# A change to a kernel

A Trainium2 kernel in raw Bass. Each change is traced through the code before it is run; then its result is given, and at the end why.

## The inputs

From the reference program:

~~~python
kernel_name = 'mk_rec_standalone_d1_rec_r8_f56a24'
_drawn_inputs = setup_inputs
def setup_inputs(seed: int=0):
    np.random.seed(seed)
    _w = jnp.asarray
    def _rec_inputs():
        import jax
        import jax.numpy as jnp
        _rk = jax.random.key(seed)
        r_users = jax.random.randint(jax.random.fold_in(_rk, 1), (1024,), 19, 49991, jnp.int32)
        return r_users
    r_users = _rec_inputs()
    def _L0_rec_setup():
        import jax, jax.numpy as jnp
        import numpy as np
        NUM_USERS = 6250
        NUM_ITEMS = 12500
        N_NODES = NUM_USERS + NUM_ITEMS
        NNZ = 250000
        LATENT = 64
        MINI = 16
        N_LAYERS = 3
        BATCH = 1024
        def _propagate(all_emb, rows, cols, vals):
            acc = all_emb
            x = all_emb
            for _ in range(N_LAYERS):
                x = jax.ops.segment_sum(vals[:, None] * x[cols], rows, num_segments=N_NODES)
                acc = acc + x
            return acc / (N_LAYERS + 1)
        def _upsample_nearest(x):
            idx = jnp.arange(LATENT) * MINI // LATENT
            return x[:, idx]
        key = jax.random.key(seed)
        ks = jax.random.split(key, 10)
        return {'emb_user': 0.1 * jax.random.normal(ks[0], (NUM_USERS, LATENT), jnp.float32), 'emb_item': 0.1 * jax.random.normal(ks[1], (NUM_ITEMS, LATENT), jnp.float32), 'bias_user': jnp.zeros((NUM_USERS, 1), jnp.float32), 'bias_item': jnp.zeros((NUM_ITEMS, 1), jnp.float32), 'mm_emb_user': 0.1 * jax.random.normal(ks[2], (NUM_USERS, MINI), jnp.float32), 'mm_emb_item': 0.1 * jax.random.normal(ks[3], (NUM_ITEMS, MINI), jnp.float32), 'graph_vals': jax.random.uniform(ks[4], (NNZ,), jnp.float32) / 32.0, 'users': jax.random.randint(ks[5], (BATCH,), 0, NUM_USERS, jnp.int32), 'graph_rows': jax.random.randint(ks[6], (NNZ,), 0, N_NODES, jnp.int32), 'graph_cols': jax.random.randint(ks[7], (NNZ,), 0, N_NODES, jnp.int32)}
    _L0_rec_all = _L0_rec_setup()
    _L0_rec_in = {k: v for k, v in _L0_rec_all.items() if k in ('emb_user', 'emb_item', 'bias_user', 'bias_item', 'mm_emb_user', 'mm_emb_item', 'graph_vals', 'graph_rows', 'graph_cols')}
    del _L0_rec_all
    return {'r_users': r_users, 'L0_rec_emb_user': _L0_rec_in['emb_user'], 'L0_rec_emb_item': _L0_rec_in['emb_item'], 'L0_rec_bias_user': _L0_rec_in['bias_user'], 'L0_rec_bias_item': _L0_rec_in['bias_item'], 'L0_rec_mm_emb_user': _L0_rec_in['mm_emb_user'], 'L0_rec_mm_emb_item': _L0_rec_in['mm_emb_item'], 'L0_rec_graph_vals': _L0_rec_in['graph_vals'], 'L0_rec_graph_rows': _L0_rec_in['graph_rows'], 'L0_rec_graph_cols': _L0_rec_in['graph_cols']}
def setup_inputs(seed=0):
    import zlib
    import numpy as np
    out = dict(_drawn_inputs(seed))
    spreads = {'L0_rec_bias_user': (0.0, 0.44), 'L0_rec_bias_item': (0.0, 0.1)}
    factors = {'L0_rec_emb_user': 8.0,
     'L0_rec_emb_item': 8.0,
     'L0_rec_mm_emb_user': 8.0,
     'L0_rec_mm_emb_item': 8.0,
     'L0_rec_graph_vals': 8.0}
    for name, (base, spread) in spreads.items():
        noise = np.random.default_rng([zlib.crc32(name.encode()), seed]).standard_normal(out[name].shape)
        drawn = base * np.exp(spread * noise) if base else spread * noise
        out[name] = jnp.asarray(drawn.astype(out[name].dtype))
    for name, factor in factors.items():
        out[name] = (out[name] * factor).astype(out[name].dtype)
    return out
~~~

## The kernel

This version passes the check below. Parts that the changes do not touch are left out, as marked.

~~~python
import itertools
from contextlib import ExitStack
import concourse.bass as bass
from concourse import mybir
FP32 = mybir.dt.float32
BF16 = mybir.dt.bfloat16
I32 = mybir.dt.int32
U16 = mybir.dt.uint16
U8 = mybir.dt.uint8
ALU = mybir.AluOpType
ACT = mybir.ActivationFunctionType
AX = mybir.AxisListType
P = 128
USERS, ITEMS, F, MINI = 6250, 12500, 64, 16
NODES = USERS + ITEMS
NNZ = 250000
BATCH = 1024
LAYERS = 3
TILES = -(-NODES // P)
LOG_N = 18
WIDE = (1 << LOG_N) // P
LOG_WIDE = LOG_N - 7
T = 1960
LAST_E = NNZ - (P - 1) * T
EVEN_P = (P - 1) // 16 * 16
FILL_ROW = 255 * P
LIFT = 24
SENTINEL = -float(1 << 100)
SUPERS = -(-TILES // 2)
BLOCK = 4
CHUNK = P * BLOCK
RUNS = TILES + 2
PAD = BLOCK - 1
PER_SUPER = PAD * (RUNS - 1) + CHUNK - 1
REAL = -(-(NNZ + SUPERS * PER_SUPER) // CHUNK)
DUMMIES = REAL * CHUNK - NNZ
EXTRA = DUMMIES - SUPERS * PER_SUPER
NEVER = 1.0e6
HALF = 64
ROWS_M = 3 * HALF
MWIDE = 16 * ROWS_M
CHUNKS_M = 4 * ROWS_M
SKIP = CHUNKS_M - REAL
CH0 = SKIP // 4 * 4
CHUNKS = CHUNKS_M - CH0
BODIES = CHUNKS // 16
REST = CHUNKS - BODIES * 16
HALVES = 2 * BODIES + 1
HALF_LOADS = [HALVES, HALVES - 1]
SENT_ROWS = [16 * (8 * BODIES + REST), 16 * 8 * BODIES]
DUOS = CHUNKS // 2
P0 = CH0 // 4
B_FIRST = (2 * HALF * 1024 - DUMMIES) // WIDE
B_EDGE = 2 * HALF * 1024 - DUMMIES - B_FIRST * WIDE
B_LEN = (HALF - B_FIRST) * WIDE
assert CH0 % 4 == 0 and REST == 4 and 0 < B_EDGE < WIDE
PIECE_P = [(P0, HALF, HALF + P0), (HALF, 2 * HALF, 0), (2 * HALF, ROWS_M, 2 * HALF)]
UB = 64
MOST_BLOCKS = (NNZ + SUPERS * (PAD * TILES + PAD)) // BLOCK
UNITS = -(-(MOST_BLOCKS + TILES * UB) // UB)
IU = 8
ITERS = -(-UNITS // IU)
ITERS += ITERS % 2
GOTS = 4
LOADS = [-(-(ITERS - g) // GOTS) for g in range(GOTS)]
UNITS = ITERS * IU
assert (ITERS - 2) % GOTS == 0
UCOLS = -(-UNITS // P)
POSTS = UNITS * UB
PARTS = 3
ROW = PARTS * BLOCK * F // 2 + BLOCK // 2
HROW = ROW // 2
assert POSTS % P == 0 and (POSTS // P) % 4 == 0
HG = 14
PAIRS = HG // 2
HIST = T // HG
assert HIST * HG == T and HIST % 2 == 0
VALUES = TILES + 1
PASSES = [(k, [j for j in range(k - 1, -1, -1) if j >= 7] if k > LOG_WIDE else [],
           [j for j in range(k - 1, -1, -1) if j < 7 or k <= LOG_WIDE]) for k in range(1, LOG_N + 1)]
PLACE_ONE = {9: 0, 10: 1, 0: 2, 1: 3, 2: 4, 3: 5, 4: 6, 5: 7, 6: 8, 7: 9, 8: 10}
PLACE_TWO = {16: 0, 17: 1, 11: 2, 12: 3, 13: 4, 14: 5, 15: 6, 9: 7, 10: 8, 7: 9, 8: 10}
STEPS, TURN = [], {}
# ... lines 84 to 89 left out
SORT_STEPS = len(STEPS)
TURNED = [sum(t <= n for t in TURN) for n in range(SORT_STEPS + 1)]
AT = [(n + TURNED[n]) % 2 for n in range(SORT_STEPS + 1)]
OWN_MASK = [t + 1 for t in TURN]
SUBS = [n - sum(m < n for m in OWN_MASK) for n in range(SORT_STEPS + 1)]
WITHIN = {2: 0, 3: 1, 4: 2, 5: 3, 6: 4, 7: 5, 8: 6, 0: 7, 1: 8}
UTILES = -(-USERS // P)
U_LANES = USERS - (UTILES - 1) * P
I_FIRST = UTILES * P - USERS
I_TILES = (NODES // P) - UTILES
I_LAST = NODES - (NODES // P) * P
SIDE = ITEMS // 2
SIDE_TILES = [(USERS + a * SIDE) // P for a in range(2)]
SIDE_LANES = [USERS + a * SIDE - t * P for a, t in enumerate(SIDE_TILES)]
SIDE_TURNS = SIDE_TILES[1] - SIDE_TILES[0] + 1
GROUPS = [(q, min(q + 4, SIDE_TURNS)) for q in range(0, SIDE_TURNS, 4)]
PIECES = [(0, 24), (24, SIDE_TURNS)]
TOT_DONE = 1 + 2 * len(PIECES)
assert SIDE_TILES[1] + SIDE_TURNS == TILES
SPLIT = 21
SPLITS = TILES // SPLIT
assert SPLITS * SPLIT == TILES
SCRATCH = 2 * SPLIT * F
XT = PARTS * F
NB = 500
MT = BATCH // P
RATINGS = [(c, min(NB, SIDE - c)) for c in range(0, SIDE, NB)]
def build(nc, users, emb_u, emb_i, bias_u, bias_i, mm_u, mm_i, vals, rows, cols, out):
    lanes_d = nc.dram_tensor("lanes_d", [1, CHUNKS_M * CHUNK], BF16)
    dummies_d = nc.dram_tensor("dummies_d", [1, B_LEN], I32)
    runs_d = nc.dram_tensor("runs_d", [1, CHUNKS_M * P], BF16)
    posts = nc.dram_tensor("posts", [POSTS + CHUNKS * P, ROW], FP32)
    unit_map = nc.dram_tensor("unit_map", [P, UCOLS], I32)
    user_rows = nc.dram_tensor("user_rows", [P * UTILES, F], FP32)
    out_v = out.rearrange("(p m) (a n) -> p m a n", m=MT, a=2)
    posts_flat = posts.rearrange("r w -> (r w)")
    with ExitStack() as ctx:
        def sb(name, shape, dt):
            return ctx.enter_context(nc.sbuf_tensor(name, shape, dt))
        def sem(name):
            return ctx.enter_context(nc.semaphore(name))
# ... lines 131 to 133 left out
        ring = sb("ring", [P, 10400], FP32)
# ... lines 135 to 157 left out
        def table(a, n, rows_=SUPERS):
            return total[0:rows_, a:a + n]
        W = RUNS + 1
# ... lines 161 to 173 left out
        lanes_b = total[:, MWIDE:MWIDE + MWIDE // 2].bitcast(BF16)
        bits_r = total[:, 2 * MWIDE:2 * MWIDE + MWIDE // BLOCK].bitcast(I32).rearrange("p (c l) -> p c l", l=P)
        runs_b = total[:, 4608:4608 + MWIDE // BLOCK // 2].bitcast(BF16)
        vals_m = sb("vals_m", [P, CHUNKS, BLOCK], FP32)
        signs = vals_m[:, 0:7 * P // BLOCK, :].rearrange("p c b -> p (c b)")
        diagonals = vals_m[:, 7 * P // BLOCK:14 * P // BLOCK, :].rearrange("p c b -> p (c b)")
        lanes_m = sb("lanes_m", [P, CHUNKS, BLOCK], BF16)
        dest_m = sb("dest_m", [P, CHUNKS], I32)
        dparts = sb("dparts", [P, SUPERS, 2, PARTS], BF16)
# ... lines 183 to 190 left out
        halves_m = ring[:, 4096:4096 + 16 * ROW].bitcast(BF16).rearrange("p (q w) -> p q w", w=2 * HROW)
        msg_parts = halves_m[:, :, 0:2 * PARTS * F].rearrange("p q (x w) -> p x q w", x=PARTS)
        msg_lanes = halves_m[:, :, 2 * PARTS * F:2 * HROW]
        vring = ring[:, 10272:10336].rearrange("p (h e) -> p h e", h=2)
        dring = ring[:, 10336:10352].bitcast(I32).rearrange("p (h e) -> p h e", h=2)
        found = ring[:, 10352:10368].rearrange("p (h e) -> p h e", h=2)
        scaled = [new[:, s * 512:(s + 1) * 512] for s in range(2)]
        scaled_high = [scaled[s].bitcast(BF16).rearrange("p (q w t) -> p q w t", w=2 * F, t=2)[:, :, :, 1] for s in range(2)]
        scaled_byte = [[scaled[s].bitcast(U8).rearrange("p (e t) -> p e t", t=4)[:, :, t] for t in (1, 0)] for s in range(2)]
        digits = [new[:, 1024 + s * 512:1536 + s * 512].bitcast(BF16).rearrange("p (k e) -> p k e", k=2) for s in range(2)]
        power = [new[:, 2048 + s * 256:2304 + s * 256].bitcast(BF16) for s in range(2)]
        runs_r = new[:, SCRATCH:SCRATCH + 512].bitcast(BF16)
        rhot = new[:, SCRATCH + 512:SCRATCH + 1536].bitcast(BF16).rearrange("p (k e) -> p k e", k=2)
        super_f = ring[0:1, 8960:8960 + CHUNKS]
        order_i = ring[:, 8304:8304 + CHUNKS].bitcast(I32)
        rest = [ring[:, s * SPLIT * F:(s + 1) * SPLIT * F].rearrange("p (t f) -> p t f", f=F) for s in range(2)]
        got = [of[:, s * IU * HROW:(s + 1) * IU * HROW].rearrange("p (u w) -> p u w", w=HROW) for of in (ring, store) for s in range(2)]
        got_parts = [got[s].rearrange("p u w -> p (u w)").bitcast(BF16).rearrange("p (u w) -> p u w", u=IU) for s in range(GOTS)]
        lanes_t = [got_parts[s][:, :, 2 * PARTS * F:2 * HROW] for s in range(GOTS)]
        lanes_c = [ring[:, 5136 + s * 8:5144 + s * 8].bitcast(BF16).rearrange("p (u e) -> p u e", e=2) for s in range(GOTS)]
        spread = [ring[:, 3088 + s * 1024:4112 + s * 1024].bitcast(BF16).rearrange("p (u l e) -> p u l e", u=IU, e=2) for s in range(2)]
        rated = new[:, 0:MT * 2 * NB].rearrange("p (m a n) -> p m a n", m=MT, a=2)
        sides = ring[:, 0:SIDE_TURNS * 2 * F].rearrange("p (q a f) -> p q a f", a=2, f=F)
        user_sums = ring[:, 6400:6400 + UTILES * F]
        ustage = ring[:, 6400:7424].rearrange("p (m o f) -> p m o f", m=MT, o=2)
        who_emb = ring[:, 9600:10112].rearrange("p (m f) -> p m f", f=F)
        items_t = store[:, 0:SIDE]
        users_t = store[:, SIDE:SIDE + MT * P]
        item_bias = [store[:, (TILES + 1) * XT // 2 - SIDE:(TILES + 1) * XT // 2], total[:, TILES * F - SIDE:TILES * F]]
        iota_i = sb("iota_i", [P, RUNS], I32)
        iota_r = sb("iota_r", [P, RUNS], FP32)
# ... lines 222 to 226 left out
        earlier = sb("earlier", [P, SUPERS], FP32)
        ones_f = sb("ones_f", [P, P], FP32)
        zeros = sb("zeros", [P, RUNS], FP32)
        nothing = sb("nothing", [P, 512], BF16)
# ... lines 231 to 244 left out
        psum = ctx.enter_context(nc.psum_tensor("psum", [P, 8, 512], FP32))
# ... lines 246 to 297 left out
        s_x2 = sem("s_x2")
        s_x3 = sem("s_x3")
        s_taken = sem("s_taken")
        s_clean = sem("s_clean")
        s_idx = [sem(f"s_idx{b}") for b in range(2)]
        s_drow = sem("s_drow")
        s_rhot = sem("s_rhot")
        s_found = sem("s_found")
        s_looked = sem("s_looked")
        s_placing = sem("s_placing")
        s_orders = sem("s_orders")
        s_pace = sem("s_pace")
        s_dvepace = sem("s_dvepace")
        s_sppace = sem("s_sppace")
        s_ringed = sem("s_ringed")
        s_hots = sem("s_hots")
        s_sent = sem("s_sent")
        s_msg = sem("s_msg")
        s_scaled = sem("s_scaled")
        s_high = sem("s_high")
        s_scat = [sem(f"s_scat{h}") for h in range(2)]
        s_got = [sem(f"s_got{s}") for s in range(GOTS)]
        s_spread = sem("s_spread")
        s_laned = sem("s_laned")
        s_digits = sem("s_digits")
        s_power = sem("s_power")
        s_unit = sem("s_unit")
        s_slots = sem("s_slots")
        s_add = sem("s_add")
        s_tot = sem("s_tot")
        s_who = sem("s_who")
        s_whoidx = sem("s_whoidx")
        s_whobias = sem("s_whobias")
        s_urows = sem("s_urows")
        s_uemb = sem("s_uemb")
# ... lines 333 to 342 left out
        def of_side(a, g):
            first, last = GROUPS[g]
            lo = max(first * P, SIDE_LANES[a])
            hi = min(last * P, SIDE_LANES[a] + SIDE)
            return lo - first * P, hi - first * P, lo - SIDE_LANES[a], hi - SIDE_LANES[a]
        def copy_side(engine_copy, a, g):
            lo, hi, to, end = of_side(a, g)
            rows_a = slice(a * F, (a + 1) * F)
            return engine_copy(items_t[rows_a, to:end], psum[rows_a, g % 4, lo:hi])
        def pair(of, bit, way):
            at = (PLACE_ONE if way == 1 else PLACE_TWO)[bit]
            v = of[:, 0:WIDE].rearrange("p (a w c) -> p a w c", w=2, c=1 << at)
            return [v[:, :, 0, :]], [v[:, :, 1, :]]
        def bank_of(of, b):
            return of[:, b * 512:(b + 1) * 512].rearrange("p (i q) -> p i q", q=4)
        def bank_turned(b, way):
            if way == "out":
                return psum[:, 4 + b, :].rearrange("p (i q) -> p i q", q=4)
            return psum[:, 4 + b, :].rearrange("p (q i) -> p i q", q=4)
        def bank_natural(bank):
            return bank.rearrange("p (q m z) -> p q z m", q=4, z=4)
        def merged(of, bit, way):
            if way == 2 and bit == 10:
                cuts = ((0, WIDE, WIDE // 2), (WIDE, MWIDE, HALF))
            elif way == 2:
                cuts = ((0, MWIDE, 512 if bit == 9 else 1 << (bit - LOG_WIDE)),)
            else:
                cuts = ((0, MWIDE, 1 << WITHIN[bit]),)
            views = [of[:, a:b].rearrange("p (a w c) -> p a w c", w=2, c=c) for a, b, c in cuts]
            return [v[:, :, 0, :] for v in views], [v[:, :, 1, :] for v in views]
        def group(of, g):
            if g == 2:
                return [of[:, WIDE:MWIDE].rearrange("p (k o s) -> p o k s", o=2, s=HALF)]
            return [of[:, 0:WIDE].rearrange("p (o k s) -> p o k s", o=2, s=P)[:, :, :, g * HALF:(g + 1) * HALF]]
        def by_row(of, p):
            if p == 2 * HALF:
                return of[:, WIDE:MWIDE].rearrange("p (k o s) -> p s o k", o=2, s=HALF)
            s, n = (HALF + P0, HALF - P0) if p == P0 else (0, HALF)
            return of[:, 0:WIDE].rearrange("p (o k s) -> p s o k", o=2, s=P)[:, s:s + n, :, :]
        MSTEPS_HIGH = [16, 15, 14, 13, 12, 11, 10, 9]
        MSTEPS_LOW = [8, 7, 6, 5, 4, 3, 2, 1, 0]
        TURNS = 2 * (LOG_N - LOG_WIDE)
        KEY_SORTED = SORT_STEPS + 4 * TURNS
        KEY_M1 = KEY_SORTED + 6
        KEY_HIGH = KEY_M1 + 2 + len(MSTEPS_HIGH)
        KEY_M2 = KEY_HIGH + 6
        KEY_LOW = KEY_M2 + len(MSTEPS_LOW)
        KEY_M3 = KEY_LOW + 6
        LOAD_HIGH = SORT_STEPS + 2 + len(MSTEPS_HIGH)
        LOAD_LOW = LOAD_HIGH + len(MSTEPS_LOW)
# ... lines 393 to 398 left out
        AT_SORTED = AT[SORT_STEPS]
        MASKS_SORTED = SUBS[SORT_STEPS]
        AT_M1 = 1 - AT_SORTED
        AT_HIGH = (AT_M1 + 1 + len(MSTEPS_HIGH)) % 2
        AT_M2 = 1 - AT_HIGH
        AT_LOW = (AT_M2 + len(MSTEPS_LOW)) % 2
        AT_M3 = 1 - AT_LOW
        AHEADS = SORT_STEPS + 1 + len(MSTEPS_HIGH) + len(MSTEPS_LOW)
        block = ctx.enter_context(nc.Block())
        @block.sync
        def _(sp):
# ... lines 410 to 427 left out
            for a, b in ((0, per // 4), (per // 4, per // 2), (per // 2, 3 * per // 4), (3 * per // 4, per)):
                sp.dma_start(posts_v[:, a:b, :], blank.rearrange("p (o w) -> p o w", o=1).broadcast_to([P, b - a, 4 * ROW])).then_inc(s_zeroed, 16)
            sp.wait_ge(s_uword, 1)
            sp.dma_start(unit_map[:, :], unit_word[:, :]).then_inc(s_umap, 16)
# ... lines 432 to 441 left out
            sp.wait_ge(s_lanes, 1)
            by_row = lanes_d.rearrange("o (p e) -> (o p) e", e=WIDE)
            for a, b, s in ((0, HALF, HALF), (HALF, 2 * HALF, 0)):
                sp.dma_start(by_row[a:b, :], lanes_b[s:s + HALF, 0:WIDE]).then_inc(s_lanesd, 16)
            for h in range(2):
                sp.dma_start(by_row[P:ROWS_M, h * 1024:(h + 1) * 1024], lanes_b[h * HALF:(h + 1) * HALF, WIDE:MWIDE]).then_inc(s_lanesd, 16)
            by_run = runs_d.rearrange("o (p e) -> (o p) e", e=CHUNK)
            for a, b, s in ((0, HALF, HALF), (HALF, 2 * HALF, 0)):
                sp.dma_start(by_run[a:b, :], runs_b[s:s + HALF, 0:CHUNK]).then_inc(s_lanesd, 16)
            for h in range(2):
                sp.dma_start(by_run[P:ROWS_M, h * 256:(h + 1) * 256], runs_b[h * HALF:(h + 1) * HALF, CHUNK:CHUNK + 256]).then_inc(s_lanesd, 16)
            sp.wait_ge(s_lanesd, 128)
            sp.wait_ge(s_decoded, 1)
            for layer in range(LAYERS):
                done = layer * CHUNKS
                sp.wait_ge(s_x3, (layer + 1) * SPLITS)
                if layer == 0:
                    sp.wait_ge(s_taken, SPLITS)
                def lanes(i, h, n):
                    if layer == 0:
                        sp.wait_ge(s_rhot, i * 2 + (h + 1))
                        sp.sem_inc(s_sppace, 1)
                        sp.dma_start(runs_r[:, 0:n * P], runs_d[0:1, bass.ds(i * (16 * P) + (CH0 + h * 8) * P, n * P)].broadcast_to([P, n * P])).then_inc(s_drow, 16)
                    for b in range(n // 4):
                        sp.wait_ge(s_hots, i * 8 + (layer * DUOS + h * 4 + b * 2 + 2))
                        sp.sem_inc(s_sppace, 1)
                        sp.dma_start(idx[b], lanes_d[0:1, bass.ds(i * (16 * CHUNK) + (CH0 + h * 8 + b * 4) * CHUNK, 4 * CHUNK)].broadcast_to([P, 4 * CHUNK])).then_inc(s_idx[b], 16)
                with sp.Fori(0, BODIES) as i:
                    for h in range(2):
                        lanes(i, h, 8)
                lanes(BODIES, 0, REST)
                for h in range(2):
                    sp.wait_ge(s_scat[h], SENT_ROWS[h] * (layer + 1))
                def load(i, g):
                    t = i * GOTS + (layer * ITERS + g)
                    sp.wait_ge(s_unit, t + 1)
                    sp.sem_inc(s_sppace, 1)
                    sp.dma_start(got[g], posts_flat[bass.ds(i * (GOTS * IU * UB * ROW) + g * IU * UB * ROW, IU * UB * ROW)].rearrange(
                        "(u p w) -> p u w", u=IU, w=HROW)).then_inc(s_got[g], 16)
                with sp.Fori(0, ITERS // GOTS) as i:
                    for g in range(GOTS):
                        load(i, g)
                for g in range(ITERS % GOTS):
                    load(ITERS // GOTS, g)
            bias_rows = bias_i.rearrange("(a o n) -> a o n", a=2, o=1)
            sp.dma_start(item_bias[0], bias_rows[0].broadcast_to([P, SIDE])).then_inc(s_bias[0], 16)
            sp.wait_ge(s_tot, 1)
            sp.dma_start(user_rows.rearrange("(p t) f -> p (t f)", p=P), user_sums).then_inc(s_urows, 16)
            sp.wait_ge(s_tot, TOT_DONE)
            sp.dma_start(item_bias[1], bias_rows[1].broadcast_to([P, SIDE])).then_inc(s_bias[1], 16)
            for j, (c, w) in enumerate(RATINGS):
                for m in range(MT):
# ... lines 494 to 498 left out
        def _(act):
# ... lines 500 to 504 left out
            def ahead(n):
                if n:
                    act.wait_ge(s_load, n)
                else:
                    act.wait_ge(s_vals, 48)
                    act.wait_ge(s_blank, 4)
                if TURNED[n]:
                    act.wait_ge(s_lturn, 4 * TURNED[n])
                nc.scalar.activation(loads[1 - AT[n]][:, 0:WIDE], loads[AT[n]][:, 0:WIDE], ACT.Copy).then_inc(s_ahead, 1)
            def mask_of(n):
                act.wait_ge(s_greater, SUBS[n] + 1)
                if n >= 2:
                    act.wait_ge(s_load, n - 1)
                nc.scalar.activation(masks[n % 2].bitcast(FP32), greater[SUBS[n] % 2], ACT.Relu).then_inc(s_mask, 1)
            def bring_keys(n):
                for b in range(2):
                    act.wait_ge(s_turned, 8 * (TURNED[n] - 1) + b + 1)
                    nc.scalar.activation(bank_of(keys[AT[n]], b), bank_turned(b, TURN[n]), ACT.Copy).then_inc(s_key, 1)
            def bring_loads(n):
                act.wait_ge(s_load, n)
                for b in range(4):
                    act.wait_ge(s_turned, 8 * (TURNED[n] - 1) + 4 + b + 1)
                    nc.scalar.activation(bank_of(loads[AT[n]], b), bank_turned(b, TURN[n]), ACT.Copy).then_inc(s_lturn, 1)
            mask_of(0)
            for n in range(SORT_STEPS):
# ... lines 530 to 537 left out
            for b in range(4):
                act.wait_ge(s_turned, TN_M1 + 6 + b + 1)
                nc.scalar.activation(loads[AT_M1][:, b * 512:(b + 1) * 512].rearrange("p (q z m) -> p q z m", q=4, z=4),
                                     bank_natural(psum[:, 6 + b % 2, :]), ACT.Copy).then_inc(s_lturn, 1)
            def ahead_m(n, at):
                act.wait_ge(s_load, n)
                nc.scalar.activation(loads[1 - at], loads[at], ACT.Copy).then_inc(s_ahead, 1)
            act.wait_ge(s_novals, 1)
            act.wait_ge(s_lturn, LT_M1)
# ... lines 547 to 550 left out
            for b in range(6):
                act.wait_ge(s_turned, TN_M2 + 6 + b + 1)
                nc.scalar.activation(loads[AT_M2][:, b * 512:(b + 1) * 512], psum[:, 6 + b % 2, :], ACT.Copy).then_inc(s_lturn, 1)
            act.wait_ge(s_lturn, LT_M2)
            for n in range(len(MSTEPS_LOW)):
                ahead_m(LOAD_HIGH + n, (AT_M2 + n) % 2)
            act.wait_ge(s_load, LOAD_LOW)
            for b in range(6):
                act.wait_ge(s_turned, TN_M3 + 6 + b + 1)
                nc.scalar.activation(loads[AT_M3][:, b * 512:(b + 1) * 512], psum[:, 6 + b % 2, :], ACT.Copy).then_inc(s_lturn, 1)
            act.wait_ge(s_decoded, 1)
            act.wait_ge(s_x0, 1)
            act.wait_ge(s_zeroed, 64)
            def cast_one(layer, q):
                a, b = q * SPLIT, (q + 1) * SPLIT
                nc.scalar.activation(xparts[:, a:b, 0, :], new3[:, a:b, :], ACT.Copy).then_inc(s_x1, 1)
            def cast_two(layer, q):
                a, b = q * SPLIT, (q + 1) * SPLIT
                act.wait_ge(s_xr, layer * SPLITS + q + 1)
                nc.scalar.activation(xparts[:, a:b, 1, :], rest[q % 2], ACT.Copy).then_inc(s_x2, 1)
            for layer in range(LAYERS):
                done = layer * CHUNKS
                if layer:
                    act.wait_ge(s_add, layer * ITERS + 2)
                cast_one(layer, 0)
                for q in range(SPLITS):
                    if q + 1 < SPLITS:
                        cast_one(layer, q + 1)
                    cast_two(layer, q)
                def take_apart(i, pairs):
                    for d in range(pairs):
                        s = d % 2
                        if d % 4 == 0:
                            act.wait_ge(s_ringed, i * 2 + (layer * HALVES + d // 4 + 1))
                        act.wait_ge(s_scaled, i * 8 + (layer * DUOS + d + 5))
                        nc.scalar.activation(msg_parts[:, 0, 4 * d:4 * d + 4, :], scaled_high[s], ACT.Copy).then_inc(s_high, 1)
                        for k, scale in enumerate((2.0 ** -15, 2.0 ** -23)):
                            last = nc.scalar.activation(digits[s][:, k, :], scaled_byte[s][k], ACT.Copy, scale=scale)
                        last.then_inc(s_digits, 1)
                with act.Fori(0, BODIES) as i:
                    take_apart(i, 8)
                take_apart(BODIES, REST // 2)
                def copy_lanes(i, g):
                    act.wait_ge(s_got[g], i * 16 + (layer * LOADS[g] + 1) * 16)
                    nc.scalar.activation(lanes_c[g], lanes_t[g], ACT.Copy).then_inc(s_laned, 1)
                with act.Fori(0, ITERS // GOTS) as i:
                    for g in range(GOTS):
                        copy_lanes(i, g)
                for g in range(ITERS % GOTS):
                    copy_lanes(ITERS // GOTS, g)
            for g in range(len(GROUPS)):
                act.wait_ge(s_turns, g + 1)
                copy_side(lambda to, of: nc.scalar.activation(to, of, ACT.Copy), 0, g).then_inc(s_side[0], 1)
            act.wait_ge(s_uemb, 16 * MT)
            nc.scalar.activation(ustage, who_emb.rearrange("p m (o f) -> p m o f", o=1).broadcast_to([P, MT, 2, F]),
                                 ACT.Copy, scale=1.0 / (LAYERS + 1) ** 2).then_inc(s_ustage, 1)
            act.wait_ge(s_whobias, 16 * MT)
            for j, (c, w) in enumerate(RATINGS):
# ... lines 609 to 613 left out
        def _(pool):
# ... lines 615 to 624 left out
            def greater_of(n):
                k, j, way = STEPS[n]
                low, high = pair(keys[AT[n]], j, way)
                if n:
                    pool.wait_ge(s_key, n + 4 * TURNED[n])
                if j == k - 1 and k <= LOG_WIDE:
                    pool.wait_ge(s_flipped, k)
                if SUBS[n] >= 2:
                    pool.wait_ge(s_mask, SUBS[n] - 1)
                nc.gpsimd.tensor_tensor(greater[SUBS[n] % 2].rearrange("p (a c) -> p a c", c=low[0].shape[2]), low[0], high[0],
                                        ALU.subtract).then_inc(s_greater, 1)
# ... lines 636 to 641 left out
            for layer in range(LAYERS):
                done = layer * CHUNKS
                def scatter(i, chunks):
                    for n in range(chunks):
                        h, c = n // 8, n % 8
                        if n % 2 == 0:
                            pool.wait_ge(s_msg, i * 8 + (layer * DUOS + n // 2 + 1))
                        pool.sem_inc(s_pace, 1)
                        pool.indirect_dma_start(
                            out=posts[:, :], out_offset=bass.IndirectOffsetOnAxis(ap=dring[:, h, c:c + 1], axis=0),
                            in_=msg[:, n, :], in_offset=None).then_inc(s_scat[h], 16)
                with pool.Fori(0, BODIES) as i:
                    scatter(i, 16)
                scatter(BODIES, REST)
                pool.wait_ge(s_taken, (layer + 1) * SPLITS)
                pool.memset(new[:, :], 0.0).then_inc(s_clean, 1)
            pool.wait_ge(s_whoidx, 1)
# ... lines 659 to 668 left out
        def _(dve):
            chain = [0]
            def link(ins):
                chain[0] += 1
                ins.then_inc(s_dve, 1)
                dve.wait_ge(s_dve, chain[0])
# ... lines 675 to 685 left out
            dve.wait_ge(s_const, 9)
            dve.sem_inc(s_blank, 1)
            nc.vector.tensor_copy(lane_f[:, 0:1], lane_i[:, :])
            nc.vector.tensor_copy(iota_r[:, :], iota_i[:, :])
            nc.vector.tensor_copy(iota_l[:, :], iota_i[:, 0:P])
            nc.vector.tensor_copy(value_no[:, :, :], iota_i[:, 0:VALUES].rearrange("p (v o) -> p v o", o=1).broadcast_to([P, VALUES, 2]))
            nc.vector.tensor_scalar(place_i[:, 0:1], lane_i[:, :], 2, None, ALU.logical_shift_right)
            link(nc.vector.tensor_scalar(place_i[:, 1:2], lane_i[:, :], 3, 5, ALU.bitwise_and, ALU.logical_shift_left))
# ... lines 694 to 719 left out
            def hot_group(i, s, first):
                if not first:
                    dve.wait_ge(s_hotused, i * 2 + (s - 1))
                of = [b[:, bass.ds(i * (2 * HG) + s * HG, HG)].rearrange("p (g o c) -> p g o c", o=1, c=2) for b in (col_b, row_b)]
                split = SUPERS * HG
                for x, a, n in ((0, 0, SUPERS), (1, split, VALUES)):
                    last = nc.vector.tensor_tensor(hots[s][:, a:a + n * HG].rearrange("p (g v c) -> p g v c", g=PAIRS, c=2),
                                                   of[x].broadcast_to([P, PAIRS, n, 2]),
                                                   value_no[:, 0:n, :].rearrange("p (o v) c -> p o v c", o=1).broadcast_to([P, PAIRS, n, 2]),
                                                   ALU.is_equal)
                last.then_inc(s_hot, 1)
# ... lines 731 to 751 left out
            small = mini.rearrange("p t (f o) -> p (t f) o", o=1)
            nc.vector.tensor_tensor(new4, new4, small.broadcast_to([P, TILES * MINI, F // MINI]), ALU.add).then_inc(s_x0, 1)
            dve.wait_ge(s_hotused, HIST)
            link(nc.vector.memset(incl, 0.0))
# ... lines 756 to 773 left out
            link(nc.vector.tensor_tensor(taken[:, RUNS:W], taken[:, RUNS:W], late[0:SUPERS, :], ALU.add))
            nc.vector.tensor_scalar(blocks[:, 0:TILES], blocks[:, 0:TILES], 1.0 / BLOCK, None, ALU.mult).then_inc(s_blocks, 1)
            body = PAD * (RUNS - 1)
            nc.vector.tensor_tensor(key_f[:, 0:body].rearrange("p (r e) -> p r e", e=PAD),
# ... lines 778 to 861 left out
            def short_runs(v):
                if len(v.shape) > 3 or v.shape[2] < 512:
                    return v
                if v.shape[1] > 1:
                    return v.rearrange("p a (x c) -> p x a c", c=256)
                return v.rearrange("p a (y x c) -> p x (a y) c", y=2, c=256)
            def follow(aheads, low_v, high_v, low_vto, high_vto, mask):
                dve.wait_ge(s_ahead, aheads)
                for v, to, m in zip(high_v, low_vto, mask):
                    nc.vector.copy_predicated(short_runs(to), short_runs(m), short_runs(v))
                for v, to, m in zip(low_v, high_vto, mask):
                    last = nc.vector.copy_predicated(short_runs(to), short_runs(m), short_runs(v))
                last.then_inc(s_load, 1)
            def mask_at(n):
                return masks[n % 2].rearrange("p (a c) -> p a c", c=pair(keys[0], *STEPS[n][1:])[0][0].shape[2])
# ... lines 877 to 889 left out
            def move_values(n):
# ... lines 891 to 905 left out
                else:
                    m = m.rearrange("p a (o c) -> p a o c", o=1).broadcast_to([P, WIDE // 2 // c, 2, c])
                nc.vector.copy_predicated(to, m, of).then_inc(s_load, 1)
            def bring(n):
                dve.wait_ge(s_greater, SUBS[n])
                for b in range(4) if TURN[n] == "out" else range(2, 4):
                    dve.wait_ge(s_turned, 8 * (TURNED[n] - 1) + b + 1)
                    to = keys[AT[n]][:, b * 512:(b + 1) * 512]
                    if TURN[n] == "out":
                        t = STEPS[n][0] - LOG_WIDE - 1
                        by_q = "p (q i) -> p q i"
                        nc.vector.tensor_tensor(to.rearrange(by_q, q=4), psum[:, 4 + b, :].rearrange(by_q, q=4),
                                                signs[:, t * P:(t + 1) * P].rearrange("p (o i) -> p o i", o=1).broadcast_to([P, 4, P]),
                                                ALU.mult).then_inc(s_key, 1)
                    else:
# ... lines 921 to 935 left out
            for q in range(2):
                last = nc.vector.tensor_copy(b_keys[:, q * 512:(q + 1) * 512].rearrange("p (b l) -> p b l", b=BLOCK),
                                             b_raw[:, q * 512:(q + 1) * 512].rearrange("p (l b) -> p b l", b=BLOCK))
            last.then_inc(s_bkeys, 1)
            dve.wait_ge(s_load, SORT_STEPS)
# ... lines 941 to 961 left out
            def merge(n, j, way, keyed, at):
                low, high = merged(keys[at], j, way)
                at_m = itertools.accumulate([0] + [v.shape[1] * v.shape[2] for v in low])
                mask = [mmasks[n % 2][:, a:a + v.shape[1] * v.shape[2]].rearrange("p (a c) -> p a c", c=v.shape[2])
                        for a, v in zip(at_m, low)]
                compare(n, keyed, low, high, *merged(keys[1 - at], j, way), mask)
                dve.wait_ge(s_mask, n - SORT_STEPS + MASKS_SORTED + 1)
                follow(n, *merged(loads[at], j, way), *merged(loads[1 - at], j, way), mask)
# ... lines 970 to 980 left out
            nc.vector.tensor_copy(lanes_b, bits_m)
            link(nc.vector.tensor_scalar(bits_r, keys[AT_LOW].bitcast(I32).rearrange("p (c b l) -> p c b l", b=BLOCK, l=P)[:, :, 0, :],
                                         15, 255, ALU.logical_shift_right, ALU.bitwise_and))
            nc.vector.tensor_copy(runs_b.rearrange("p (c l) -> p c l", l=P), bits_r).then_inc(s_lanes, 1)
# ... lines 985 to 1000 left out
                firsts = slice(0, 8, 4)
                last = nc.vector.tensor_copy(super_f[:, to].rearrange(of_rows, o=2, k=2), by_row(other_i, p)[0:1, :, :, firsts])
            link(last)
            link(nc.vector.tensor_scalar(super_f, super_f, 1.0, 0.0, ALU.subtract, ALU.max))
            link(nc.vector.tensor_scalar(super_f, super_f, float(SUPERS - 1), None, ALU.min))
            link(nc.vector.tensor_scalar(super_d[:, :], super_f, float(2 * PARTS), None, ALU.mult))
            dve.wait_ge(s_orders, 1)
            nc.vector.tensor_scalar(dest_m[:, :], order_i, lane_f[:, 0:1], None, ALU.add)
            nc.vector.memset(xparts[:, TILES, :, :], 0.0).then_inc(s_decoded, 1)
            dve.wait_ge(s_uoff, 16)
            dve.sem_inc(s_hots, 4)
            dve.sem_inc(s_rhot, 1)
            dve.sem_inc(s_found, 2)
            dve.sem_inc(s_sent, 2)
            dve.sem_inc(s_scaled, 4)
            dve.sem_inc(s_unit, GOTS)
            dve.sem_inc(s_add, 2)
            offs = unit_off[:, :].rearrange("o (i u) -> o i u", u=IU)
            nc.vector.tensor_copy(first_off[:, :].rearrange("o (i u) -> o i u", u=1), offs[:, :, 0:1])
            nc.vector.tensor_tensor(slot_off[:, :].rearrange("o (i u) -> o i u", u=IU), offs,
                                    offs[:, :, 0:1].broadcast_to([1, P * UCOLS // IU, IU]), ALU.subtract).then_inc(s_slots, 1)
            dve.wait_ge(s_slots, 1)
            def keep_rest(layer, q):
                a, b = q * SPLIT, (q + 1) * SPLIT
                dve.wait_ge(s_x1, layer * SPLITS + q + 1)
                if q >= 2:
                    dve.wait_ge(s_x3, layer * SPLITS + q - 1)
                nc.vector.tensor_tensor(rest[q % 2], new3[:, a:b, :], xparts[:, a:b, 0, :], ALU.subtract).then_inc(s_xr, 1)
            def take(layer, q):
                a, b = q * SPLIT, (q + 1) * SPLIT
                if layer == 0:
                    nc.vector.tensor_copy(total3[:, a:b, :], new3[:, a:b, :]).then_inc(s_taken, 1)
                else:
                    nc.vector.tensor_tensor(total3[:, a:b, :], total3[:, a:b, :], new3[:, a:b, :], ALU.add).then_inc(s_taken, 1)
            def third_part(layer, q):
                a, b = q * SPLIT, (q + 1) * SPLIT
                dve.wait_ge(s_x2, layer * SPLITS + q + 1)
                dve.wait_ge(s_xr, layer * SPLITS + q + 1)
                nc.vector.tensor_tensor(xparts[:, a:b, 2, :], rest[q % 2], xparts[:, a:b, 1, :], ALU.subtract).then_inc(s_x3, 1)
            for layer in range(LAYERS):
                done = layer * CHUNKS
                dve.wait_ge(s_lanesd, 128)
                keep_rest(layer, 0)
                for q in range(SPLITS):
                    if q + 1 < SPLITS:
                        keep_rest(layer, q + 1)
                    third_part(layer, q)
                dve.wait_ge(s_x3, (layer + 1) * SPLITS)
                def scale(d):
                    by_edge = "p (e f) -> p e f"
                    nc.vector.tensor_tensor(scaled[d % 2].rearrange(by_edge, f=F), psum[:, d % 4, :].rearrange(by_edge, f=F),
                                            vring[:, d // 4, d % 4 * 8:d % 4 * 8 + 8].rearrange("p (e o) -> p e o", o=1).broadcast_to([P, 8, F]),
                                            ALU.mult).then_inc(s_scaled, 1)
                def low_parts(i, d, at):
                    g = layer * DUOS + at + 1
                    s, q = d % 2, slice(4 * d, 4 * d + 4)
                    dve.wait_ge(s_high, i * 8 + g)
                    nc.vector.tensor_scalar(power[s].bitcast(U16).rearrange("p (q w) -> p q w", q=4), msg_parts[:, 0, q, :].bitcast(U16), 0xFF80, None,
                                            ALU.bitwise_and).then_inc(s_power, 1)
                    dve.wait_ge(s_power, i * 8 + g)
                    dve.wait_ge(s_digits, i * 8 + g)
                    nc.vector.tensor_tensor(msg_parts[:, 1:PARTS, q, :], digits[s].rearrange("p k (q w) -> p k q w", q=4),
                                            power[s].rearrange("p (o q w) -> p o q w", o=1, q=4).broadcast_to([P, 2, 4, 2 * F]),
                                            ALU.mult).then_inc(s_msg, 1)
                def run_hots(landed, looked, n=8):
                    dve.wait_ge(s_drow, landed)
                    if looked is not None:
                        dve.wait_ge(s_looked, looked)
                    for k in range(2):
                        last = nc.vector.tensor_scalar(rhot[:, k, 0:n * P], runs_r[:, 0:n * P], lane_f[:, k:k + 1], None, ALU.is_equal)
                    last.then_inc(s_rhot, 1)
                def place(i, h, n):
                    dve.wait_ge(s_looked, i * 2 + (h + 1))
                    nc.vector.tensor_reduce(found[:, h, 0:n], psum[:, 4 + h, 0:n * PARTS].rearrange("p (c x) -> p c x", x=PARTS),
                                            AX.X, ALU.add).then_inc(s_found, 1)
                    dve.wait_ge(s_found, i * 2 + (h + 3))
                    at = bass.ds(i * 16 + h * 8, n)
                    nc.vector.tensor_tensor(dest_m[:, at], found[:, h, 0:n], dest_m[:, at], ALU.add).then_inc(s_placing, 1)
                def refill(i, h, first, n):
                    if layer == 0:
                        dve.wait_ge(s_placing, i * 2 + (h + 1))
                    if layer or not first:
                        dve.wait_ge(s_scat[h], i * 128 + layer * SENT_ROWS[h])
                    if layer == 0:
                        dve.sem_inc(s_dvepace, 1)
                    at = bass.ds(i * 16 + h * 8, n)
                    nc.vector.tensor_copy(dring[:, h, 0:n], dest_m[:, at])
                    nc.vector.tensor_copy(msg_lanes[:, h * 16:h * 16 + 2 * n, :], lanes_m[:, at, :].rearrange("p s (a e) -> p (s a) e", e=2))
                    nc.vector.tensor_copy(vring[:, h, 0:n * BLOCK].rearrange("p (s e) -> p s e", e=BLOCK), vals_m[:, at, :]).then_inc(s_ringed, 1)
                def send(i, first, final=False, pairs=8):
                    for d in range(pairs):
                        h, j = d // 4, d % 4
                        dve.wait_ge(s_sent, i * 8 + (layer * DUOS + d + 1))
                        if not (first and d < 2):
                            if d % 4 == 2:
                                dve.wait_ge(s_ringed, i * 2 + (layer * HALVES + h + 1))
                            scale((d + 6) % 8)
                        if j % 2 == 0:
                            dve.wait_ge(s_idx[j // 2], i * 32 + (layer * HALF_LOADS[j // 2] + h + 1) * 16)
# ... lines 1100 to 1105 left out
                        if j == 1:
# ... lines 1107 to 1109 left out
                            refill(i, h, first, n)
                        if layer and first and d < SPLITS:
                            take(layer, d)
                        if layer == 0 and j == 2:
                            run_hots(i * 32 + 16 * (h + 2), i * 2 + (h + 1), REST if final and h == 1 else 8)
                if layer == 0:
                    for q in range(SPLITS):
                        take(0, q)
                    run_hots(16, None)
# ... lines 1119 to 1130 left out
                for d in range(2):
                    dve.wait_ge(s_sent, (layer + 1) * DUOS + d + 1)
                    scale(d)
                for d in range(2):
                    low_parts(BODIES, d, d)
                def prepare(i, s, at_g):
                    it = layer * ITERS + s
                    dve.wait_ge(s_laned, i * 2 + (it + 1))
                    for q in range(2):
                        nc.vector.tensor_tensor(spread[s % 2][:, 4 * q:4 * q + 4, :, :],
                                                lanes_c[at_g][:, 4 * q:4 * q + 4, :].rearrange("p u (o e) -> p u o e", o=1).broadcast_to([P, 4, P, 2]),
                                                wide_lane[:, :, :].rearrange("p (o l) e -> p o l e", o=1).broadcast_to([P, 4, P, 2]),
                                                ALU.is_equal).then_inc(s_spread, 1)
                def add(i, s, at_t):
                    it = layer * ITERS + s
                    dve.wait_ge(s_unit, i * 2 + (it + GOTS + 1))
                    dve.wait_ge(s_add, i * 2 + (it + 2))
                    tiles = new[:, bass.ds(at_t, IU * F)]
                    nc.vector.tensor_tensor(tiles, tiles, psum[:, s % 2, :], ALU.add).then_inc(s_add, 1)
                def tiles_at(first, n):
                    return nc.values_load_multi_w_load_instructions(
                        first_off[0:1, bass.ds(first, n)], engines=(mybir.EngineType.DVE,), min_val=0,
                        max_val=(TILES - 1) * F, skip_runtime_bounds_check_because="the chip clamps each to (TILES - 1) * F above")[1]
# ... lines 1154 to 1156 left out
                add(0, 0, tiles_at(0, 1)[0])
                with dve.Fori(0, (ITERS - 2) // GOTS) as i:
                    at_t = tiles_at(i * GOTS + 1, GOTS)
                    for g in range(GOTS):
                        prepare(i * 2, 2 + g, (2 + g) % GOTS)
                        add(i * 2, 1 + g, at_t[g])
                add(ITERS // 2, -1, tiles_at(ITERS - 1, 1)[0])
            dve.wait_ge(s_add, LAYERS * ITERS + 2)
            nc.vector.tensor_tensor(user_sums, total[:, 0:UTILES * F], new[:, 0:UTILES * F], ALU.add).then_inc(s_tot, 1)
            for p, e in PIECES:
# ... lines 1167 to 1187 left out
        def _(pe):
# ... lines 1189 to 1213 left out
                def columns_of(side, b, q):
                    if TURN[n] == "out":
                        return side[:, b * 512:(b + 1) * 512].rearrange("p (i q) -> p q i", q=4)[:, q, :]
                    return side[:, (4 * b + q) * P:(4 * b + q + 1) * P]
# ... lines 1218 to 1232 left out
            def room(b, key_from, keyed, load_from):
                if b >= 2:
                    if b - 2 < keyed:
                        pe.wait_ge(s_key, key_from + b - 1)
                    else:
                        pe.wait_ge(s_lturn, load_from + b - 2 - keyed + 1)
            def flat_turn(of, b, q):
                n = 4 * b + q
                return of[:, n * P:(n + 1) * P]
            def sorted_turn(of, b, q):
                return of[:, 0:WIDE].rearrange("p (l r) -> p r l", r=16)[:, b + 4 * q, :]
# ... lines 1244 to 1277 left out
            for layer in range(LAYERS):
                done = layer * CHUNKS
                if layer:
                    pe.wait_ge(s_add, layer * ITERS + 2)
                else:
                    pe.wait_ge(s_lturn, LT_M3)
                    pe.wait_ge(s_decoded, 1)
                def supers(i, n):
                    return nc.values_load_multi_w_load_instructions(
                        super_d[0:1, bass.ds(i * 16 + n, 4)], engines=(mybir.EngineType.PE,), min_val=0,
                        max_val=(SUPERS - 1) * 2 * PARTS, skip_runtime_bounds_check_because="the chip clamps each above")[1]
                def look_up(i, h, chunks=8):
                    pe.wait_ge(s_rhot, i * 2 + (h + 2))
                    pe.wait_ge(s_found, i * 2 + (h + 1))
                    for m in range(chunks):
                        if m % 4 == 0:
                            at_d = supers(i, h * 8 + m)
                        for k in range(2):
                            last = pe.matmul(psum[:, 4 + h, m * PARTS:(m + 1) * PARTS], rhot[:, k, m * P:(m + 1) * P],
                                             dflat[:, bass.ds(at_d[m % 4] + k * PARTS, PARTS)], start=(k == 0), stop=(k == 1))
                    last.then_inc(s_looked, 1)
                def sums(i, final=False, chunks=16):
                    for n in range(chunks):
                        d, c = n // 2, n % 4
                        if c == 0:
                            at_d = supers(i, n)
                        if n % 2 == 0:
                            pe.wait_ge(s_hots, i * 8 + (layer * DUOS + d + 5))
                            pe.wait_ge(s_scaled, i * 8 + (layer * DUOS + d + 1))
                        for b in range(BLOCK):
                            for k in range(2):
                                of = hot[d % 2][:, k, n % 2 * CHUNK + b * P:n % 2 * CHUNK + (b + 1) * P]
                                for x in range(PARTS):
                                    last = pe.matmul(psum[:, d % 4, (n % 2 * BLOCK + b) * F:(n % 2 * BLOCK + b + 1) * F], of,
                                                     xflat[:, bass.ds(at_d[c] * F + (k * XT + x * F), F)],
                                                     start=(k == 0 and x == 0), stop=(k == 1 and x == PARTS - 1), skip_group_check=True)
                        if n % 2 == 1:
                            last.then_inc(s_sent, 1)
                        if layer == 0 and n % 8 == 7:
                            look_up(i + n // 8, 1 - n // 8, REST if final and n == 15 else 8)
                if layer:
                    with pe.Fori(0, BODIES) as i:
                        sums(i)
                else:
                    look_up(0, 0)
                    with pe.Fori(0, BODIES - 1) as i:
                        sums(i)
                    sums(BODIES - 1, True)
                sums(BODIES, chunks=REST)
                pe.wait_ge(s_scaled, (layer + 1) * DUOS + 4)
                def add_up(i, g):
                    s, it = g % 2, layer * ITERS + g
                    _, at_u = nc.values_load_multi_w_load_instructions(
                        slot_off[0:1, bass.ds(i * (GOTS * IU) + g * IU, IU)], engines=(mybir.EngineType.PE,), min_val=0,
                        max_val=(IU - 1) * F, skip_runtime_bounds_check_because="each tile has a unit, so that IU units in a row meet at most IU tiles")
                    pe.wait_ge(s_add, i * GOTS + (it + 1))
                    pe.matmul(psum[:, s, :], nothing[:, 0:P], nothing[:, :], start=True, stop=True, skip_group_check=True)
                    for u in range(IU):
                        if u % 4 == 0:
                            pe.wait_ge(s_spread, i * (2 * GOTS) + (it * 2 + u // 4 + 1))
                        for e in range(2):
                            for x in range(PARTS):
                                last = pe.matmul(psum[:, s, bass.ds(at_u[u], F)], spread[s][:, u, :, e],
                                                 got_parts[g][:, u, (2 * x + e) * F:(2 * x + e + 1) * F], start=False, stop=True, skip_group_check=True)
                    last.then_inc(s_unit, 1)
                with pe.Fori(0, ITERS // GOTS) as i:
                    for g in range(GOTS):
                        add_up(i, g)
                for g in range(ITERS % GOTS):
                    add_up(ITERS // GOTS, g)
            for g, (first, end) in enumerate(GROUPS):
                pe.wait_ge(s_tot, 3 if end <= PIECES[0][1] else TOT_DONE)
# ... lines 1350 to 1374 left out
_INS = ["r_users", "L0_rec_emb_user", "L0_rec_emb_item", "L0_rec_bias_user", "L0_rec_bias_item",
        "L0_rec_mm_emb_user", "L0_rec_mm_emb_item", "L0_rec_graph_vals", "L0_rec_graph_rows",
        "L0_rec_graph_cols"]
def kernel(**inputs):
# ... lines 1379 to 1384 left out
    for name in _INS:
# ... lines 1386 to 1389 left out
        args.append(nc.dram_tensor(name, a.shape, _mybir.dt.from_np(a.dtype), kind="ExternalInput").ap())
    args.append(nc.dram_tensor("out", (BATCH, ITEMS), _mybir.dt.float32, kind="ExternalOutput").ap())
# ... lines 1392 to 1395 left out
~~~

## The check

Each version is built for the chip and then run in the instruction-level simulator with its race detector on. The run must end, and the outputs must be finite and agree with the reference within bounds. A version can fail by a data race, a semaphore race, a deadlock, NaN or inf, wrong values, a read of memory that it has not written, or a refusal by the build. The simulator fills memory that was never written with NaN and refuses most reads of bytes that still belong to an earlier tile.

## Change 1, to the kernel above

~~~diff
--- before.py
+++ after.py
@@ -28,6 +28,7 @@
 SENTINEL = -float(1 << 100)
 SUPERS = -(-TILES // 2)
 BLOCK = 4
+OWN_EDGES = 6
 CHUNK = P * BLOCK
 RUNS = TILES + 2
 PAD = BLOCK - 1
@@ -314,6 +315,7 @@
         s_sent = sem("s_sent")
         s_msg = sem("s_msg")
         s_scaled = sem("s_scaled")
+        s_eased = sem("s_eased")
         s_high = sem("s_high")
         s_scat = [sem(f"s_scat{h}") for h in range(2)]
         s_got = [sem(f"s_got{s}") for s in range(GOTS)]
@@ -582,6 +584,12 @@
                         s = d % 2
                         if d % 4 == 0:
                             act.wait_ge(s_ringed, i * 2 + (layer * HALVES + d // 4 + 1))
+                        act.wait_ge(s_sent, i * 8 + (layer * DUOS + d + 3))
+                        for e in range(OWN_EDGES, 2 * BLOCK):
+                            last = nc.scalar.activation(scaled[s][:, e * F:(e + 1) * F], psum[:, d % 4, e * F:(e + 1) * F], ACT.Copy,
+                                                        scale=vring[:, d // 4, d % 4 * 8 + e:d % 4 * 8 + e + 1])
+                        last.then_inc(s_eased, 1)
+                        act.wait_ge(s_eased, i * 8 + (layer * DUOS + d + 5))
                         act.wait_ge(s_scaled, i * 8 + (layer * DUOS + d + 5))
                         nc.scalar.activation(msg_parts[:, 0, 4 * d:4 * d + 4, :], scaled_high[s], ACT.Copy).then_inc(s_high, 1)
                         for k, scale in enumerate((2.0 ** -15, 2.0 ** -23)):
@@ -1013,6 +1021,7 @@
             dve.sem_inc(s_found, 2)
             dve.sem_inc(s_sent, 2)
             dve.sem_inc(s_scaled, 4)
+            dve.sem_inc(s_eased, 4)
             dve.sem_inc(s_unit, GOTS)
             dve.sem_inc(s_add, 2)
             offs = unit_off[:, :].rearrange("o (i u) -> o i u", u=IU)
@@ -1048,8 +1057,9 @@
                 dve.wait_ge(s_x3, (layer + 1) * SPLITS)
                 def scale(d):
                     by_edge = "p (e f) -> p e f"
-                    nc.vector.tensor_tensor(scaled[d % 2].rearrange(by_edge, f=F), psum[:, d % 4, :].rearrange(by_edge, f=F),
-                                            vring[:, d // 4, d % 4 * 8:d % 4 * 8 + 8].rearrange("p (e o) -> p e o", o=1).broadcast_to([P, 8, F]),
+                    own = OWN_EDGES * F
+                    nc.vector.tensor_tensor(scaled[d % 2][:, 0:own].rearrange(by_edge, f=F), psum[:, d % 4, 0:own].rearrange(by_edge, f=F),
+                                            vring[:, d // 4, d % 4 * 8:d % 4 * 8 + OWN_EDGES].rearrange("p (e o) -> p e o", o=1).broadcast_to([P, OWN_EDGES, F]),
                                             ALU.mult).then_inc(s_scaled, 1)
                 def low_parts(i, d, at):
                     g = layer * DUOS + at + 1
@@ -1304,6 +1314,7 @@
                         if n % 2 == 0:
                             pe.wait_ge(s_hots, i * 8 + (layer * DUOS + d + 5))
                             pe.wait_ge(s_scaled, i * 8 + (layer * DUOS + d + 1))
+                            pe.wait_ge(s_eased, i * 8 + (layer * DUOS + d + 1))
                         for b in range(BLOCK):
                             for k in range(2):
                                 of = hot[d % 2][:, k, n % 2 * CHUNK + b * P:n % 2 * CHUNK + (b + 1) * P]
@@ -1325,6 +1336,7 @@
                     sums(BODIES - 1, True)
                 sums(BODIES, chunks=REST)
                 pe.wait_ge(s_scaled, (layer + 1) * DUOS + 4)
+                pe.wait_ge(s_eased, (layer + 1) * DUOS + 4)
                 def add_up(i, g):
                     s, it = g % 2, layer * ITERS + g
                     _, at_u = nc.values_load_multi_w_load_instructions(
~~~

### Trace

1. The diff, hunk by hunk.
 - `OWN_EDGES = 6` is a new constant.
 - `s_eased` is a new semaphore.
 - In `take_apart`, ACT gains a wait on `s_sent`. It also gains two Copy activations (e = 6, 7) from `psum[:, d % 4, 384:512]` into `scaled[s][:, 384:512]`, scaled by `vring` columns, with one `s_eased` increment and a wait on it.
 - DVE adds 4 to `s_eased` at set-up.
 - `scale` on DVE shrinks to columns 0:384 of the bank and of `scaled`, and to 6 `vring` values.
 - PE waits on `s_eased` before each pair, and again before `add_up`.

2. Is the count of `s_eased` right? It starts at 4. ACT adds 1 per pair, so after global pair G it reads 4 + G + 1 = G + 5. ACT's own wait is `i * 8 + (layer * DUOS + d + 5)`.
 - First trip, layer 0, d = 0: it waits for 5 and gets 5. At i = 3, d = 2, G = 26: it waits for 31 and gets 31.
 - The tail, `take_apart(BODIES, REST // 2)`, runs 2 pairs, so a layer has 8·BODIES + 2 = DUOS increments.
 - PE's closing wait `(layer + 1) * DUOS + 4` equals the final count. The counts agree.

3. Could the DVE set-up increment and ACT's increments meet one wait in either order? ACT first waits `s_ringed` >= 1, which DVE signals in `refill`, after its `sem_inc(s_eased, 4)` in the same stream. So the 4 is in place before ACT's first increment. Every value above 4 then has a single source. Closed.

4. Does ACT read a finished bank? `s_sent` starts at 2 and PE adds 1 after each pair, giving G + 3 after pair G. The new wait is `i * 8 + (layer * DUOS + d + 3)`, which is exactly pair G finished. PE's matmuls complete in program order by the Trainium skill's TensorE page, so `last.then_inc(s_sent, 1)` covers the whole bank.

5. Could PE overwrite the bank while ACT reads it? Within a layer, pair G + 4 reuses the bank of pair G. PE waits `s_eased` >= (G + 4) + 1 = G + 5, the value after ACT finished pair G. `s_scaled` gives the same guard for DVE's 384 columns. `add_up` writes banks 0 and 1 after both totals. `look_up` uses banks 4 and 5. PE against each reader is ordered.

6. Is there a cycle? ACT pair G needs PE pair G and the ring. PE pair G needs ACT pair G - 4. DVE's scale of G needs PE pair G. ACT already depended on PE through `s_scaled`. No new loop closes.

7. Who writes `vring` before ACT reads it? DVE's `refill` copies it and increments `s_ringed`. ACT waits at d = 0 for i*2 + layer*HALVES + 1 and at d = 4 for one more. For reuse, `refill` waits on `s_scat[h]`. Those scatters need `s_msg`, which needs `s_high`, issued by ACT after its `s_eased` wait, so the old values have been read. Closed for both halves.

8. Does ACT's early write to `scaled` hit `new` data still needed? `scaled` is new[:, 0:1024]. In layer 0 every `take(0, q)` precedes `send`. In later layers `take(layer, 0)` reads new[:, 0:1344] at d = 0, while ACT may start as soon as `s_ringed` rises. That rise comes from `refill` at j == 1 (d = 1), behind `take(layer, 0)` on DVE's in-order queue. `take(layer, 1)` starts at column 1344, past `scaled`. ACT's `digits` (from column 1024) still follow `s_scaled`, hence `scale(0)` at d = 2, after `take(layer, 1)`. `keep_rest` has been waited on through the `s_x3` chain. Closed.

9. Reuse of `scaled[s]` at pair d + 2: its readers are ACT's own `scaled_high` and `scaled_byte` activations; ACT's wait on `s_eased` at pair d + 1 covers them before ACT writes there again, and DVE's wait on `s_digits` in `low_parts` before DVE does. The 384:512 range is written only by ACT, 0:384 only by DVE. Pool's `memset(new)` follows the last `s_msg`. Before `scaled_high`, ACT waits on both `s_eased` and `s_scaled`. The bytes are covered.

10. Operand legality: ACT may read PSUM and write fp32 to SBUF, and the scale is a [128, 1] fp32 SBUF operand, which the ScalarE page allows. One fp32 multiply per element gives the same product as before. Values are not disturbed.

11. What orders ACT's read of the bank against DVE's read of it? For pair G = 0, DVE runs `scale(0)` at send d = 2 after `wait_ge(s_sent, 3)`. ACT runs its two activations after `wait_ge(s_sent, 3)`. Both reads are on `psum[:, 0, ...]`, all 128 partitions, columns 0:384 and 384:512, in one 2 KiB bank.
 - ACT's `wait_ge(s_scaled, ...)` stands after its reads, and `scale` has no wait on `s_eased` in its body.
 - DVE's `low_parts` waits on `s_high`, but for pair G that comes after the scaling of G. A wait for an earlier pair does not reach ACT's reads of pair G.
 - At a middle pair, G = 26, both gates are `s_sent` >= 29.
 - At the tail, the printed `dve.wait_ge(s_sent, (layer + 1) * DUOS + d + 1); scale(d)` and ACT's wait (layer*DUOS + 8·BODIES + d + 3) are the same number.
 So one PE increment releases both engines onto one bank.

12. Does disjointness of columns save it? The Trainium skill's PSUM page says any two engines on the same bank and 32-partition quadrant at once collide, reads against reads included and disjoint columns included, and colliding reads return wrong data. All four quadrants are shared here. The kernel's `copy_side` splits a bank by partition halves, 0:64 for ACT, which leaves quadrants apart; the new split does not. Part of `send` is left out, but the tail shows both gates without it.

13. Weighing: semaphore counts, buffer reuse and liveness all close. The remaining fault is the unordered ACT and DVE access to one PSUM bank, from the first pair on. It would be reported as a bank conflict if the detector treats two readers as the chip does. Should it judge only overlapping bytes, the values would come out right. The forecast is a bank-conflict race.

Verdict before the run: it fails with a data race (chance of passing: 35 in 100).

### Result

The version failed with a data race.

~~~text
PsumBankConflict: PSUM bank conflict (core 0): DVE READ(psum) and the earlier Activation READ(psum) both use PSUM bank 0, partitions 0-31, and nothing orders them: the earlier instruction is Activation instruction #452 and engine DVE is only synchronized with Activation instructions through #450.
Prior Instruction I-1849 : ACT Activation out=[dt.float32@new_set+448:[[9856, 128], [1, 64]]] in=[dt.float32@psum_set+448:[[4096, 128], [1, 64]], 0, dt.float32@ring_set+10279:[[10400, 128], [1, 1]], 0] func=ActivationFunctionType.Copy  update:S[s_eased]++1
Current Instruction I-5359 : DVE TensorTensor wait:S[s_ringed]>=1 out=[dt.float32@new_set:[[9856, 128], [1, 384]]] in=[dt.float32@psum_set:[[4096, 128], [1, 384]], dt.float32@ring_set+10272:[[10400, 128], [1, 6], [0, 64]]] op=AluOpType.mult  update:S[s_scaled]++1
~~~

## Trying a fix

Step 11 found this fault. Activation #452 is pair 0's `e = 7` copy (`psum_set+448`, scale at `ring_set+10279`); I-5359 is `scale(0)` on columns 0:384, and DVE is synchronized with Activation only through #450. ACT must wait on that pair's `s_scaled` before its reads.

~~~diff
--- before.py
+++ after.py
@@ -586,4 +586,5 @@
                             act.wait_ge(s_ringed, i * 2 + (layer * HALVES + d // 4 + 1))
                         act.wait_ge(s_sent, i * 8 + (layer * DUOS + d + 3))
+                        act.wait_ge(s_scaled, i * 8 + (layer * DUOS + d + 5))
                         for e in range(OWN_EDGES, 2 * BLOCK):
                             last = nc.scalar.activation(scaled[s][:, e * F:(e + 1) * F], psum[:, d % 4, e * F:(e + 1) * F], ACT.Copy,
@@ -591,5 +592,4 @@
                         last.then_inc(s_eased, 1)
                         act.wait_ge(s_eased, i * 8 + (layer * DUOS + d + 5))
-                        act.wait_ge(s_scaled, i * 8 + (layer * DUOS + d + 5))
                         nc.scalar.activation(msg_parts[:, 0, 4 * d:4 * d + 4, :], scaled_high[s], ACT.Copy).then_inc(s_high, 1)
                         for k, scale in enumerate((2.0 ** -15, 2.0 ** -23)):
~~~

For pair G, `s_scaled` reaches G + 5 only after DVE has read the bank, so ACT's two copies follow it. DVE returns to that bank at pair G + 4, behind PE, which waited on `s_eased`. The tail uses the same function. No count changes, and no cycle closes, because `scale` of pair G needs no ACT work on pair G. What remains is a hidden fault in lines left out. Chance of passing: 88 in 100.

The patched version passed the check.

The run confirms that with ACT's wait on `s_scaled` moved ahead of its two copies, the check finds no conflict and no wrong values; the patched version was not run on a chip. It cures the fault and keeps the 6 and 2 edge split. It gives up ACT's copies running beside `scale` of the same pair. "ACT must wait" is too strong: `scale` waiting on that pair's `s_eased` would also order the reads. The tail shares `take_apart`, so no other place needs mending.

## Why change 1 failed

The rule that decides the case is in the Trainium skill's PSUM page: two engines on one bank and quadrant at once collide, even read against read at disjoint columns. Before the change DVE was the only reader of each pair's sums, and PE's wait on `s_scaled` protected the bank. A chip whose accesses overlap would report `PSUM_COLLISION` and mostly return wrong data (not run).

The trace in hindsight. The forecast was right. Step 11 decided it, and its counts hold: 3 for pair 0, 29 for pair 26, and equal thresholds at the tail because DUOS = 8·BODIES + 2. Step 12 supplied the rule. The result settles the doubt in step 13: the detector does flag two readers, at disjoint columns. The patched version passed with the split kept, which fits the weighing that counts, reuse and liveness close. Steps 7 and 8 lean on partly left-out `send` for where `refill` is called, though I-5359's wait for `s_ringed` >= 1 agrees with it. Step 12's remark on `copy_side` shows only ACT's half, rows 0:64; the other engine's lines are left out.

To carry over. When two of TensorE, ScalarE and VectorE use one PSUM bank, check that something orders their accesses within each 32-partition quadrant that both touch, even at disjoint columns and even if both only read.
